# A change to a kernel

A Trainium2 kernel in raw Bass for eight cores. Each change is traced through the code before it is run; then its result is given, and at the end why.

## The kernel

This version passes the check below. Parts that the changes do not touch are left out, as marked.

~~~python
import concourse.bass as bass
from concourse import mybir
from contextlib import ExitStack
F32 = mybir.dt.float32
F32R = mybir.dt.float32r
U8 = mybir.dt.uint8
I32 = mybir.dt.int32
ALU = mybir.AluOpType
ACT = mybir.ActivationFunctionType
AX = mybir.AxisListType
CORES = 8
P = 128
SEQS, SEQ, D, DC = 64 // CORES, 64, 128, 96
TILES = SEQS * SEQ // P
# ... lines 15 to 19 left out
A0, F0, A1, F1, A2, F2, A3, F3 = PHASES = range(8)
ATTENTION = (A0, A1, A2, A3)
EXPERT = (F0, F1, F2, F3)
HEADS, DH = 16, 8
HP = HEADS // 2
# ... lines 25 to 27 left out
KEYS3 = 2 * SEQ
MASKED = 1e30
EXPERTS = {F0: 32, F1: 8, F2: 8, F3: 4}
TOP = {F0: 6, F1: 2, F2: 2, F3: 2}
SHARED = {F0: 1, F1: 2, F2: 1}
CHUNKS = {F0: 17, F1: 18, F2: 9}
ROUTED = {p: CHUNKS[p] - SHARED[p] for p in CHUNKS}
SPREADS = {F0: 16, F1: 8, F2: 8}
# ... lines 36 to 40 left out
ROUTER_AT = {F0: slice(0, 32), F1: slice(32, 40), F2: slice(40, 48), F3: slice(48, 52)}
# ... lines 42 to 46 left out
PIECES = {F0: 4, F1: 3, F2: 2}
START = {(A0, 0): 0, (A0, 1): 11, (A1, 0): 37, (A1, 1): 54, (A2, 0): 72.3, (A2, 1): 90.3, (A3, 0): 102.5, (A3, 1): 120,
         (F0, 0): 12, (F0, 1): 28, (F1, 0): 49, (F1, 1): 66, (F2, 0): 83.5, (F2, 1): 101, (F3, 0): 116.6, (F3, 1): 133}
LOOP = {(F0, 0): 17, (F0, 1): 34, (F1, 0): 51.6, (F1, 1): 69.6, (F2, 0): 90, (F2, 1): 107.5}
# ... lines 51 to 81 left out
def in_turn(*programs):
    at = [[next(program), i] for i, program in enumerate(programs)]
    while at:
        soonest = min(at)
        try:
            soonest[0] = next(programs[soonest[1]])
        except StopIteration:
            at.remove(soonest)
def build(nc, A, out):
    with ExitStack() as ctx:
        K = allocate(nc, ctx, A, out)
# ... lines 93 to 111 left out
ROUTE_STEPS = {F0: 33 - 4, F1: 18 - 2, F2: 19 - 2, F3: 24 - 2}
CA, CB, CC, CD = 4, 5, 6, 7
D_BANK, R_BANK = 2, 3
def allocate(nc, ctx, A, out):
    K = Kernel()
    K.A, K.out = A, out
    def sb(name, shape, dt=F32):
        return ctx.enter_context(nc.sbuf_tensor(name, shape, dt))
# ... lines 120 to 125 left out
    K.ln = {}
    for name, phases in (("attention", ATTENTION), ("expert", EXPERT)):
# ... lines 128 to 133 left out
        L.x_done = signal(f"{name}_x_done", per(TG, *ATTENTION) if A0 in phases else per(1, F0, F1, F2) | {F3: TG})
# ... lines 135 to 140 left out
    K.yT_a = sb("yT_attention", [P, GC])
    K.yT_f = [sb(f"yT_expert_{i}", [P, GC]) for i in range(2)]
    K.q_psum = signal("q_psum", {A0: 1, A1: 1, A2: 2})
    K.q_ready = signal("q_ready", {A0: 1, A1: 1, A2: 2})
    K.kbd_ready = signal("kbd_ready", per(TG, A0, A1))
    K.s_psum = signal("s_psum", per(TG, *ATTENTION))
    K.max_steps = signal("max_steps", {A0: TG, A1: 2 * TG, A2: TG, A3: 2 * TG})
    K.shift_ready = signal("shift_ready", per(TG, *ATTENTION))
    K.probs_ready = signal("probs_ready", per(TG, *ATTENTION))
    K.pT_psum = signal("pT_psum", per(TG, *ATTENTION))
    K.pT_ready = signal("pT_ready", per(TG, *ATTENTION))
    K.av_psum = signal("av_psum", per(TG, *ATTENTION))
    K.sum_steps = signal("sum_steps", per(TG, *ATTENTION))
    K.out_ready = signal("out_ready", per(TG, *ATTENTION))
    K.oT_psum = signal("oT_psum", per(TG, A1, A2, A3))
    K.oT_ready = signal("oT_ready", per(TG, A1, A2, A3))
    K.proj_psum = signal("proj_psum", per(TG, A1, A2, A3))
    K.bias_added = signal("bias_added", per(1, *ATTENTION) | {F3: 1})
    K.qkv_psum = signal("qkv_psum", {A3: TG})
    K.qk_raw = signal("qk_raw", {A3: TG})
    K.squares = signal("squares", {A3: TG})
    K.vlat_ready = signal("vlat_ready", {A3: TG})
    K.rms_steps = signal("rms_steps", {A3: 2 * TG})
    K.rms_ready = signal("rms_ready", {A3: TG})
    K.qk_normed = signal("qk_normed", {A3: TG})
    K.qkT_psum = signal("qkT_psum", {A3: 2})
    K.qkT_ready = signal("qkT_ready", {A3: 2})
    K.gu_psum = signal("gu_psum", CHUNKS | {F3: 2 * TG})
    K.th_ready = signal("th_ready", CHUNKS)
    K.gate_made = signal("gate_made", CHUNKS)
    K.prod_made = signal("prod_made", CHUNKS)
    K.hid_made = signal("hid_made", {F0: ROUTED[F0], F1: ROUTED[F1]})
    K.yc_made = signal("yc_made", {F2: ROUTED[F2]})
    K.c_psum = signal("c_psum", {p: SPREADS[p] // 2 for p in CHUNKS})
    K.c_ready = signal("c_ready", {p: SPREADS[p] // 2 for p in CHUNKS})
    K.down_done = signal("down_done", CHUNKS | {F3: E3})
    K.dt_ready = signal("dt_ready", per(1, *CHUNKS))
    K.outT_psum = signal("outT_psum", per(1, *CHUNKS))
    K.logits_psum = signal("logits_psum", per(1, *EXPERT))
    K.logits_ready = signal("logits_ready", {F0: 1})
    K.exp_ready = signal("exp_ready", per(1, F1, F2, F3))
    K.route_steps = signal("route_steps", ROUTE_STEPS)
    K.cw_psum = signal("cw_psum", per(1, *CHUNKS))
    K.cw_steps = signal("cw_steps", per(1, *CHUNKS))
    K.cwT_ready = signal("cwT_ready", per(1, *CHUNKS))
    K.hid_ready = signal("hid_ready", {F3: Q3})
    K.sq_ready = signal("sq_ready", {F3: TG})
    K.var_steps = signal("var_steps", {F3: TG})
    K.rinv_ready = signal("rinv_ready", {F3: TG})
    K.z_ready = signal("z_ready", {F3: TG})
    K.zT_psum = signal("zT_psum", {F3: Q3})
    K.mix_steps = signal("mix_steps", {F3: E3})
    K.onorm_steps = signal("onorm_steps", {F3: 2 * TG + 2})
    K.onorm_factors = signal("onorm_factors", {F3: 1})
    K.ctx_loaded = once("ctx_loaded")
    K.ctxT_loaded = once("ctxT_loaded")
    K.x_loaded = once("x_loaded")
    K.columns_loaded = once("columns_loaded")
    K.rows_loaded = once("rows_loaded")
    K.first_c_loaded = once("first_c_loaded")
    K.first_loaded = once("first_loaded")
    K.router_loaded = once("router_loaded")
    K.w_c_loaded = once("w_c_loaded")
    K.w_x_loaded = once("w_x_loaded")
    K.mask_loaded = once("mask_loaded")
    K.experts_loaded = {p: once(f"experts_loaded_{p}") for p in EXPERTS}
    K.stored = once("stored")
    K.ctx_steps = once("ctx_steps")
    K.ctx_factors = once("ctx_factors")
    K.ctxn_ready = once("ctxn_ready")
    K.cT_psum = once("cT_psum")
    K.cT_ready = once("cT_ready")
    K.const_steps = once("const_steps")
    K.padded = once("padded")
    K.gates_ready = once("gates_ready")
    K.rows_scaled = once("rows_scaled")
    K.fill = once("fill")
    K.sel_ready = once("sel_ready")
    K.sel_steps = once("sel_steps")
    K.maskbias = once("maskbias")
    K.k_psum, K.k_ready = once("k_psum"), once("k_ready")
    K.v_psum, K.v_ready = once("v_psum"), once("v_ready")
    K.k2_psum, K.k2_ready = once("k2_psum"), once("k2_ready")
    K.v2_psum, K.v2_ready = once("v2_psum"), once("v2_ready")
    K.k3_psum, K.k3_raw = once("k3_psum"), once("k3_raw")
    K.k3_steps, K.k3_factors, K.k3_normed = once("k3_steps"), once("k3_factors"), once("k3_normed")
    K.k3T_psum, K.k3_ready = once("k3T_psum"), once("k3_ready")
    K.v3_psum, K.v3_ready = once("v3_psum"), once("v3_ready")
    K.w3_steps = once("w3_steps")
    K.bias3_psum = once("bias3_psum")
    K.bias3_steps = once("bias3_steps")
    K.X = sb("X", [P, TILES, D])
    K.mask_words = sb("mask_words", [P, TILES, SEQ // 4], I32)
    K.mask = K.mask_words[:, :, :].bitcast(U8)
    K.ident = sb("ident", [P, P])
    K.cols = sb("cols", [P, N_COLUMNS])
    K.rows = sb("rows", [P, N_ROWS])
    K.router = sb("router", [P, 52])
    K.logit_bias3 = sb("logit_bias3", [P, E3])
    K.w_first = sb("w_first", [P, D])
    K.w_first_c = sb("w_first_c", [P, 2 * D])
    K.w_x = sb("w_x", [P, 14 * D])
    K.w_c = sb("w_c", [P, 12 * D])
    K.ctx = sb("ctx", [P, TILES, DC])
    K.ctxn = sb("ctxn", [P, TILES, DC])
    K.cT = {A0: sb("cT_first", [P, COLS]), A1: sb("ctxT", [P, COLS]), A3: sb("cT_last", [P, COLS])}
    K.cT[A2] = K.cT[A1]
    K.cstats = sb("cstats", [P, TILES, 6])
    K.cmv = sb("cmv", [P, TILES, 2])
    K.crstd = sb("crstd", [P, 2, TILES])
    K.minus_half = sb("minus_half", [P, 32])
# ... lines 252 to 254 left out
    K.sel = {F0: sb("sel_pairs", [P, 16, P], F32R), F1: sb("sel_ones", [P, 8, P], F32R)}
    K.sel[F2] = K.sel[F1]
    K.cwT = {F0: sb("cwT_32", [P, GC], F32R), F1: sb("cwT_8", [P, GC], F32R)}
    K.cwT[F2] = K.cwT[F1]
    K.diag = sb("diag", [P, HP])
    K.kT = {p: sb(f"kT_{p}", [P, TILES, 2, SEQ]) for p in (A0, A1)}
    K.vd_small = sb("vd_small", [P, 2, TILES * 2 * HP * 2 * (DH + 1)])
    K.vd = {p: K.vd_small[:, i, :].rearrange("p (t y j x) -> p t y j x", t=TILES, y=2, j=HP)
# ... lines 263 to 265 left out
    K.k3 = sb("k3", [P, TILES, 2, 2, SEQ])
# ... lines 267 to 269 left out
    raw1 = sb("raw1", [P, CHUNKS[F1] * 3 * P])
    at = CHUNKS[F2] * 3 * P
    K.raw = {F0: raw[:, :], F1: raw1[:, :], F2: raw[:, 0:at]}
# ... lines 273 to 276 left out
    K.work = sb("work", [P, 8192])
# ... lines 278 to 299 left out
class Views:
    def __init__(self):
        self.at = {}
    def take(self, place, *shape):
        n = 1
        for x in shape:
# ... lines 306 to 309 left out
        assert v.shape[1] == n, (at, n)
        names = " ".join("abcde"[:len(shape)])
        if len(shape) > 1:
            v = v.rearrange(f"p ({names}) -> p {names}", **{n: x for n, x in zip("abcde", shape)})
        return v
def carve(K, p):
    V = Views()
    a, w = K.attn, K.work
    if p in (A0, A1):
        V.pT = [V.take(a, HP, P) for _ in range(2)]
        V.kbd = [V.take(a, 2, HP, SEQ) for _ in range(2)]
        V.probs = [V.take(a, HEADS, SEQ) for _ in range(2)]
# ... lines 322 to 326 left out
    if p == A2:
# ... lines 328 to 331 left out
        V.probs = [V.take(a, PAIRS2, 2, SEQ) for _ in range(2)]
# ... lines 333 to 369 left out
def half(x):
    return slice(SEQ * x, SEQ * (x + 1))
# ... lines 372 to 379 left out
def sync_program(nc, sp, K):
# ... lines 381 to 383 left out
    def load_experts(p):
        J, n = CHUNKS[p], PIECES[p]
        for i in range(n):
            lo, hi = (x * J // n * 3 * P for x in (i, i + 1))
            sp.dma_start(K.raw[p][:, lo:hi], A[f"experts_{p}"][:, lo:hi]).then_inc(K.experts_loaded[p], 16)
# ... lines 389 to 393 left out
    sp.dma_start(K.rows[:, :], A["rows"].to_broadcast([P, N_ROWS])).then_inc(K.rows_loaded, 16)
# ... lines 395 to 400 left out
    for x in range(2):
        sp.dma_start(K.mask_words[half(x), :, :], mask[x:x + 1].to_broadcast([SEQ, TILES, SEQ // 4]))\
            .then_inc(K.mask_loaded, 16)
    load_experts(F1)
# ... lines 405 to 422 left out
def normed_vector(nc, dve, K, p, g):
# ... lines 424 to 436 left out
    dve.tensor_scalar(L.rstd[:, 0, :], L.mv[:, :, 1], a, b, ALU.mult, ALU.add).then_inc(steps.sem, steps.one())
# ... lines 438 to 443 left out
    if p == F3:
# ... lines 445 to 450 left out
        dve.tensor_scalar(w, w, EPS, None, ALU.add).then_inc(steps.sem, steps.one())
    steps.ended()
def power(nc, pool, K, out, source, ready):
    pool.tensor_tensor(out, source, K.minus_half[:, 0:source.shape[1]], ALU.pow).then_inc(ready, 1)
def normed_pool(nc, pool, K, p, g):
# ... lines 456 to 459 left out
    if p in K.bias_row:
# ... lines 461 to 464 left out
        pool.tensor_tensor(x, x, K.bias_row[p].unsqueeze(1).to_broadcast([P, TG, D]), ALU.add)\
# ... lines 466 to 470 left out
def turn_rows(nc, K, bank, source):
    for i in range(TG):
        last = nc.tensor.transpose(bank[:, i * P:(i + 1) * P], source[:, i, :], K.ident[:, :])
# ... lines 474 to 483 left out
def residual(nc, dve, K, p, g, i, t, src):
# ... lines 485 to 487 left out
    dve.scalar_tensor_tensor(out=K.X[:, t, :], in0=src, scalar=K.gates[:, p // 2:p // 2 + 1], in1=K.X[:, t, :],
                             op0=ALU.mult, op1=ALU.add).then_inc(L.x_done.sem, 1)
# ... lines 490 to 496 left out
def small_context_tensor(nc, pe, K, p, at):
    W, mm, i = K.w[p], nc.tensor.matmul, ATTENTION.index(p)
    k_bank, v_bank = ((1, 2), (3, 0))[i]
    if p == A0:
        yield at
        pe.wait_ge(K.const_steps, 3)
        pe.wait_ge(K.ctxn_ready, 1)
        for t in range(TILES):
            last = nc.tensor.transpose(K.bank[0][0:DC, t * P:(t + 1) * P], K.ctxn[:, t, :], K.ident[:, :])
# ... lines 506 to 520 left out
    for t in range(TILES):
        for y in range(2):
            for h in range(2):
                cols = slice((2 * t + y) * n, (2 * t + y + 1) * n)
                last = mm(K.bank[v_bank][half(h), cols], K.cT[p][:, t * P + y * SEQ:t * P + (y + 1) * SEQ],
                          w[:, :, h, :], start=True, stop=True)
    last.then_inc(K.v_psum, 1)
def small_context_scalar(nc, act, K, p, at):
# ... lines 529 to 546 left out
    act.wait_ge(K.fill, VD_FILLED)
# ... lines 548 to 552 left out
def keys_spread_pool(nc, pool, K, p, g, i):
# ... lines 554 to 560 left out
    for y in range(2):
        last = pool.tensor_tensor(V.kbd[i][:, y, :, :], K.kT[p][:, t, y, :].unsqueeze(1).to_broadcast([P, HP, SEQ]),
                                  K.diag[:, :].unsqueeze(2).to_broadcast([P, HP, SEQ]), ALU.mult)
    last.then_inc(K.kbd_ready.sem, 1)
S_SMALL = ((CA, CB), (CA, CB))
PT_SMALL = ((CC, CD), (CA, CB))
O_SMALL, OT_SMALL = (CC, CA), (CD, CB)
def small_tensor(nc, pe, K, p, g):
    V, W, L, at = K.v[p], K.w[p], K.ln[p], START[p, g]
    bank, mm = K.bank, nc.tensor.matmul
    def scores(i):
# ... lines 572 to 577 left out
        for y in range(2):
            for x in range(2):
                last = mm(bank[banks[x]][half(y), :], V.q[half(x), i * P + y * SEQ:i * P + (y + 1) * SEQ],
                          kbd[half(x), y, :], start=True, stop=True)
        last.then_inc(K.s_psum.sem, 1)
    def turned(i):
        pe.wait_ge(K.probs_ready.sem, K.probs_ready.value(p, g, i + 1))
        pr = V.probs[i].rearrange("p h k -> p (h k)")
        for j in range(HP):
            last = nc.tensor.transpose(bank[PT_SMALL[i][j // 4]][:, (j % 4) * P:(j % 4 + 1) * P],
                                       pr[:, j * P:(j + 1) * P], K.ident[:, :])
# ... lines 589 to 597 left out
    def output_turned(i):
        pe.wait_ge(K.out_ready.sem, K.out_ready.value(p, g, i + 1))
        nc.tensor.transpose(bank[OT_SMALL[i]][:, 0:P], V.out[:, i, :], K.ident[:, :]).then_inc(K.oT_psum.sem, 1)
# ... lines 601 to 640 left out
def small_scalar(nc, act, K, p, g):
# ... lines 642 to 646 left out
    def turned(i):
        act.wait_ge(K.pT_psum.sem, K.pT_psum.value(p, g, i + 1))
        lo, hi = PT_SMALL[i]
        act.activation(V.pT[i], K.ps[:, lo:hi + 1, :].rearrange("p b (j q) -> p (b j) q", q=P), ACT.Copy)\
# ... lines 651 to 674 left out
def small_vector(nc, dve, K, p, g):
    V, at = K.v[p], START[p, g]
    per_tile = K.max_steps.counts[p] // TG
    def scores_of(i):
        lo, hi = S_SMALL[i]
        return K.ps[:, lo:hi + 1, :].rearrange("p b (h k) -> p (b h) k", k=SEQ)
# ... lines 681 to 689 left out
    def shift(i):
        dve.wait_ge(K.max_steps.sem, K.max_steps.value(p, g, (i + 1) * per_tile))
        mxb = V.max[:, i, :].unsqueeze(2).to_broadcast([P, HEADS, SEQ])
# ... lines 693 to 697 left out
    def outputs(i):
# ... lines 699 to 702 left out
        dve.tensor_tensor(V.out[:, i, :].rearrange("p (h d) -> p h d", h=HEADS), o[:, :, 0:DH],
                          V.rsum[:, i].unsqueeze(2).to_broadcast([P, HEADS, DH]), ALU.mult).then_inc(K.out_ready.sem, 1)
# ... lines 705 to 727 left out
def l2_context_tensor(nc, pe, K):
# ... lines 729 to 737 left out
    for t in range(TILES):
        yield CONTEXT + PAIRS2 + t
        pe.wait_ge(K.k2_ready, t + 1)
        for y in range(2):
            for h in range(2):
                last = mm(K.bank[banks[t]][half(h), y * n:(y + 1) * n], c[:, t * P + y * SEQ:t * P + (y + 1) * SEQ],
# ... lines 744 to 759 left out
def l2_tensor(nc, pe, K, g):
# ... lines 761 to 768 left out
    def scores(i):
        tiled_first(nc, K, bank[S_L2[i][0]], V.q[half(0), 0, i * P:(i + 1) * P], K.k2[half(0), 0, 0:8])
        for j in range(PAIRS2):
            for h in range(2):
                for y in range(2):
                    tok = slice((TG * g + i) * P + y * SEQ, (TG * g + i) * P + (y + 1) * SEQ)
                    last = mm(bank[S_L2[i][h]][half(y), j * SEQ:(j + 1) * SEQ],
                              V.q[half(h), j, i * P + y * SEQ:i * P + (y + 1) * SEQ], K.k2[half(h), j, tok],
                              start=True, stop=True)
        last.then_inc(K.s_psum.sem, 1)
    def turned(i):
        pe.wait_ge(K.probs_ready.sem, K.probs_ready.value(p, g, i + 1))
        for j in range(PAIRS2):
            last = nc.tensor.transpose(bank[PT_L2[i]][:, j * P:(j + 1) * P],
                                       V.probs[i][:, j, :, :].rearrange("p h k -> p (h k)"), K.ident[:, :])
# ... lines 784 to 794 left out
    def output_turned(i):
        pe.wait_ge(K.out_ready.sem, K.out_ready.value(p, g, i + 1))
        for j in range(PAIRS2):
            last = nc.tensor.transpose(bank[OT_L2[i]][:, j * P:(j + 1) * P],
                                       V.out[:, i, j, :, :].rearrange("p h d -> p (h d)"), K.ident[:, :])
# ... lines 800 to 822 left out
    if g == 0:
        pe.wait_ge(K.v2_ready, TILES)
        pe.wait_ge(K.fill, FILLED)
# ... lines 826 to 870 left out
def l2_vector(nc, dve, K, g):
    p = A2
    V, at = K.v[p], START[p, g]
    def scores_of(i):
        lo, hi = S_L2[i]
        return K.ps[:, lo:hi + 1, 0:PAIRS2 * SEQ].rearrange("p h (j k) -> p h j k", k=SEQ)
# ... lines 877 to 879 left out
    def shift(i):
        dve.wait_ge(K.max_steps.sem, K.max_steps.value(p, g, i + 1))
        dve.tensor_tensor(V.probs[i].rearrange("p j h k -> p h j k"), scores_of(i),
                          V.max[:, i, :, :].unsqueeze(3).to_broadcast([P, 2, PAIRS2, SEQ]), ALU.subtract)\
            .then_inc(K.shift_ready.sem, 1)
    def outputs(i):
        dve.wait_ge(K.av_psum.sem, K.av_psum.value(p, g, i + 1))
        lo, hi = O_L2[i]
        o = K.ps[:, lo:hi + 1, 0:PAIRS2 * (DH2 + 1)].rearrange("p h (j d) -> p h j d", j=PAIRS2)
        dve.reciprocal(V.rsum[:, i], o[:, :, :, DH2]).then_inc(K.sum_steps.sem, 1)
        dve.wait_ge(K.sum_steps.sem, K.sum_steps.value(p, g, i + 1))
        dve.tensor_tensor(V.out[:, i].rearrange("p j h d -> p h j d"), o[:, :, :, 0:DH2],
                          V.rsum[:, i].unsqueeze(3).to_broadcast([P, 2, PAIRS2, DH2]), ALU.mult).then_inc(K.out_ready.sem, 1)
# ... lines 893 to 911 left out
def l3_context_tensor(nc, pe, K):
# ... lines 913 to 919 left out
    for t in range(TILES):
        for y in range(2):
            n = (2 * t + y) % 4
            last = mm(K.bank[(CC, CD)[t // 2]][half(0), n * D:(n + 1) * D], c[:, t * P + y * SEQ:t * P + (y + 1) * SEQ],
# ... lines 924 to 927 left out
    for t in range(TILES):
        last = nc.tensor.transpose(K.bank[CB][:, t * P:(t + 1) * P], K.v[A3].knormed[:, t, :], K.ident[:, :])
# ... lines 930 to 946 left out
def l3_context_vector(nc, dve, K):
# ... lines 948 to 950 left out
    dve.wait_ge(K.fill, FILLED)
    dve.tensor_scalar(K.mb[:, :, 0:SEQ], K.mask, 1.0, MASKED, ALU.subtract, ALU.mult).then_inc(K.maskbias, 1)
    yield at + 1.5
    dve.wait_ge(K.k3_raw, 2)
    dve.tensor_reduce(V.kss, V.ksq.rearrange("p t (h d) -> p (t h) d", h=2), axis=AX.X, op=ALU.add).then_inc(K.k3_steps, 1)
# ... lines 956 to 959 left out
    dve.tensor_tensor(V.knormed.rearrange("p t (h d) -> p (t h) d", h=2), V.kraw.rearrange("p t (h d) -> p (t h) d", h=2),
                      V.krms.unsqueeze(2).to_broadcast([P, 2 * TILES, DH2]), ALU.mult).then_inc(K.k3_normed, 1)
# ... lines 962 to 969 left out
def l3_tensor(nc, pe, K, g):
# ... lines 971 to 973 left out
    def projected(i):
        b = bank[QKV_L3[i]]
        mm(b[:, 0:2 * D], K.yT_a[:, i * P:(i + 1) * P], W["qk"], start=True, stop=True)
        for y in range(2):
            last = mm(b[half(1), (2 + y) * D:(3 + y) * D], K.yT_a[:, i * P + y * SEQ:i * P + (y + 1) * SEQ], W["v"],
                      start=True, stop=True)
        last.then_inc(K.qkv_psum.sem, 1)
    def scores(i):
        t = TG * g + i
        tiled_first(nc, K, bank[S_L3[i][0]], V.q[half(0), i * P:(i + 1) * P], K.k3[half(0), t, 0, 0, 0:8])
        for y in range(2):
            for h in range(2):
                last = mm(bank[S_L3[i][h]][half(y), 0:KEYS3], V.q[half(h), i * P + y * SEQ:i * P + (y + 1) * SEQ],
                          K.k3[half(h), t, y, :, :].rearrange("p c k -> p (c k)"), start=True, stop=True)
        last.then_inc(K.s_psum.sem, 1)
    def turned(i):
        pe.wait_ge(K.probs_ready.sem, K.probs_ready.value(p, g, i + 1))
        for h in range(2):
            last = nc.tensor.transpose(bank[PT_L3[i]][:, h * P:(h + 1) * P], V.probs[i][:, h, :], K.ident[:, :])
# ... lines 993 to 1001 left out
    def output_turned(i):
        pe.wait_ge(K.out_ready.sem, K.out_ready.value(p, g, i + 1))
        nc.tensor.transpose(bank[OT_L3[i]][:, 0:P], V.out[:, i].rearrange("p h d -> p (h d)"), K.ident[:, :])\
# ... lines 1005 to 1020 left out
    for x in range(2):
        for i in range(TG):
            last = nc.tensor.transpose(bank[(CC, CD)[x]][:, i * P:(i + 1) * P], V.normed[:, x, i, :], K.ident[:, :])
# ... lines 1024 to 1036 left out
    if g == 0:
        pe.wait_ge(K.v3_ready, 1)
        pe.wait_ge(K.fill, FILLED)
# ... lines 1040 to 1104 left out
def l3_vector(nc, dve, K, g):
    p = A3
    V, at = K.v[p], START[p, g]
    def square_means(i):
        dve.wait_ge(K.squares.sem, K.squares.value(p, g, i + 1))
        steps = Steps(K.rms_steps, p, g, 2 * i)
        dve.tensor_reduce(V.ss[:, i, :], V.sq[:, i, :, :].rearrange("p c (h d) -> p (c h) d", h=2), axis=AX.X,
                          op=ALU.add).then_inc(steps.sem, steps.one())
        dve.wait_ge(steps.sem, steps.value())
        dve.tensor_scalar(V.ss[:, i, :], V.ss[:, i, :], 1.0 / DH2, 1e-16, ALU.mult, ALU.max).then_inc(steps.sem, steps.one())
    def rms_normed(i):
        dve.wait_ge(K.rms_ready.sem, K.rms_ready.value(p, g, i + 1))
        dve.wait_ge(K.qk_raw.sem, K.qk_raw.value(p, g, i + 1))
        dve.tensor_tensor(V.normed[:, :, i, :].rearrange("p c (h d) -> p c h d", h=2),
                          V.raw[:, i, :, :].rearrange("p c (h d) -> p c h d", h=2),
                          V.rms[:, i, :].rearrange("p (c h) -> p c h", c=2).unsqueeze(3).to_broadcast([P, 2, 2, DH2]),
                          ALU.mult).then_inc(K.qk_normed.sem, 1)
    def shift(i):
        steps = Steps(K.max_steps, p, g, 2 * i)
        lo, hi = S_L3[i]
# ... lines 1125 to 1127 left out
        dve.tensor_tensor(pr, K.ps[:, lo:hi + 1, 0:KEYS3], K.mb[:, TG * g + i, :].unsqueeze(1).to_broadcast([P, 2, KEYS3]),
                          ALU.add).then_inc(steps.sem, steps.one())
# ... lines 1130 to 1134 left out
        dve.tensor_tensor(pr, pr, mx.unsqueeze(2).to_broadcast([P, 2, KEYS3]), ALU.subtract).then_inc(K.shift_ready.sem, 1)
    def outputs(i):
# ... lines 1137 to 1140 left out
        dve.tensor_tensor(V.out[:, i], o[:, :, 0:DH2], V.rsum[:, i].unsqueeze(2).to_broadcast([P, 2, DH2]),
# ... lines 1142 to 1160 left out
def expert_of(p, j):
    r = j - SHARED[p]
    return r // 2 if p == F1 else r
# ... lines 1164 to 1169 left out
def down_at(p, g, j):
    L, J = LOOP[p, g], CHUNKS[p]
# ... lines 1172 to 1174 left out
def spread_at(p, g, r):
    first, each = {F0: (5.0, 0.35), F1: (4.5, 0.6), F2: (-0.6, 0.5)}[p]
# ... lines 1177 to 1185 left out
def experts_front_tensor(nc, pe, K, p, g):
# ... lines 1187 to 1205 left out
    for i in range(TG):
        last = nc.tensor.transpose(r_bank[0:cw.shape[2], i * P:(i + 1) * P], cw[:, i, :], K.ident[:, :])
    last.then_inc(K.cw_psum.sem, 1)
    if p == F0 and g == 0:
        pe.wait_ge(K.sel_ready, 2)
    for k in range(SPREADS[p] // 2):
# ... lines 1212 to 1216 left out
        for x in range(2):
            last = mm(r_bank[:, x * GC:(x + 1) * GC], K.sel[p][:, 2 * k + x, :], K.cwT[p][:, :], start=True, stop=True)
# ... lines 1219 to 1236 left out
def experts_down_tensor(nc, pe, K, p, g):
    V, L, J, SH = K.v[p], K.ln[p], CHUNKS[p], SHARED[p]
# ... lines 1239 to 1251 left out
    for i in range(TG):
        last = nc.tensor.transpose(d_bank[:, i * P:(i + 1) * P], V.dt[:, i * P:(i + 1) * P], K.ident[:, :])
# ... lines 1254 to 1278 left out
def experts_scalar(nc, act, K, p, g):
    V, J = K.v[p], CHUNKS[p]
# ... lines 1281 to 1310 left out
def experts_vector(nc, dve, K, p, g):
    V, L, J = K.v[p], K.ln[p], CHUNKS[p]
    for j in range(J):
# ... lines 1314 to 1317 left out
        dve.scalar_tensor_tensor(out=V.gate[n % 2], in0=V.th[n % 2], scalar=1.0, in1=bank[:, 0:GC], op0=ALU.add,
# ... lines 1319 to 1329 left out
    dve.tensor_tensor(x, K.bank[D_BANK][:, 0:GC], x, ALU.add).then_inc(L.x_done.sem, 1)
R1_STEPS = {F1: 5, F2: 3, F3: 4}
ROUTE_PARTS = {F0: 8, F1: 3, F2: 1, F3: 1}
def route_views(K, p):
# ... lines 1334 to 1337 left out
    def take(*shape):
        nonlocal at
        n = 1
        for x in shape:
# ... lines 1342 to 1344 left out
        assert at <= tile.shape[1]
        if len(shape) > 1:
            v = v.rearrange("p (a b) -> p a b", a=shape[0])
# ... lines 1348 to 1354 left out
    R.best, R.tmp, R.d, R.e, R.sel, R.cw = (take(TG, n) for n in (8, E, E, E, E, E))
# ... lines 1356 to 1361 left out
def top_marks(nc, dve, R, steps, out, values, threshold, E):
    thr = threshold.to_broadcast([P, TG, E])
    dve.tensor_tensor(out, values, thr, ALU.is_gt).then_inc(steps.sem, steps.one())
    dve.tensor_tensor(flat(R.equal, E), values, thr, ALU.is_equal).then_inc(steps.sem, steps.one())
    dve.wait_ge(steps.sem, steps.value())
    dve.tensor_reduce(R.n, out, axis=AX.X, op=ALU.add).then_inc(steps.sem, steps.one())
def top_ranks(nc, dve, R, steps, E):
    one_row = "p t e -> p (t e)"
    dve.tensor_tensor_scan(flat(R.rank, E).rearrange(one_row), R.resets[E].rearrange(one_row),
                           flat(R.equal, E).rearrange(one_row), 0.0, ALU.mult, ALU.add).then_inc(steps.sem, steps.one())
    dve.wait_ge(steps.sem, steps.value())
def top_pick(nc, dve, R, steps, out, E, k):
    tmp = R.tmp[:, :, 0:E]
    dve.tensor_tensor(tmp, flat(R.rank, E), R.n.to_broadcast([P, TG, E]), ALU.add).then_inc(steps.sem, steps.one())
    dve.wait_ge(steps.sem, steps.value())
    dve.scalar_tensor_tensor(out=tmp, in0=tmp, scalar=float(k), in1=flat(R.equal, E), op0=ALU.is_le,
                             op1=ALU.mult).then_inc(steps.sem, steps.one())
    dve.wait_ge(steps.sem, steps.value())
    dve.tensor_tensor(out, out, tmp, ALU.add).then_inc(steps.sem, steps.one())
    dve.wait_ge(steps.sem, steps.value())
def best8(nc, dve, R, steps, values):
    dve.wait_ge(steps.sem, steps.value())
    dve.tensor_copy(R.touch, values[:, :, 0:1]).then_inc(steps.sem, steps.one())
    for t in range(TG):
        dve.max(R.best[:, t, :], values[:, t, :]).then_inc(steps.sem, steps.one())
    dve.wait_ge(steps.sem, steps.value())
def route_first(nc, dve, K, p, g, steps, bank):
    R = route_views(K, p)
    if p == F0:
        return
    dve.wait_ge(K.logits_psum.sem, K.logits_psum.value(p, g, 1))
    n = EXPERTS[p]
    lg = bank[:, 0:TG * n].rearrange("p (t e) -> p t e", t=TG)
    if p == F1:
        dve.tensor_tensor(R.score, lg, K.ebias1.unsqueeze(1).to_broadcast([P, TG, 8]), ALU.add).then_inc(steps.sem, steps.one())
        best8(nc, dve, R, steps, R.score)
        dve.tensor_tensor(R.d, R.score, R.best[:, :, 0:1].to_broadcast([P, TG, 8]), ALU.subtract).then_inc(steps.sem, steps.one())
    elif p == F2:
        dve.tensor_copy(R.score, lg).then_inc(steps.sem, steps.one())
        dve.wait_ge(steps.sem, steps.value())
        dve.tensor_reduce(R.sum, R.score, axis=AX.X, op=ALU.max).then_inc(steps.sem, steps.one())
        dve.wait_ge(steps.sem, steps.value())
        dve.tensor_tensor(R.d, R.score, R.sum.to_broadcast([P, TG, 8]), ALU.subtract).then_inc(steps.sem, steps.one())
    else:
        L = K.ln[F3]
        dve.wait_ge(L.factors.sem, L.factors.value(p, g, 2))
        r2 = L.rstd[:, 3, :].unsqueeze(2)
        dve.tensor_tensor(R.tmp[:, :, 0:4], lg, r2.to_broadcast([P, TG, 4]), ALU.mult).then_inc(steps.sem, steps.one())
        dve.wait_ge(steps.sem, steps.value())
        dve.tensor_tensor(R.score[:, :, 0:4], R.tmp[:, :, 0:4], K.logit_bias3[:, :].unsqueeze(1).to_broadcast([P, TG, 4]),
                          ALU.add).then_inc(steps.sem, steps.one())
        dve.wait_ge(steps.sem, steps.value())
        dve.tensor_reduce(R.sum, R.score, axis=AX.X, op=ALU.max).then_inc(steps.sem, steps.one())
        dve.wait_ge(steps.sem, steps.value())
        dve.tensor_tensor(R.d, R.score, R.sum.to_broadcast([P, TG, 8]), ALU.subtract).then_inc(steps.sem, steps.one())
    assert steps.n == R1_STEPS[p]
def route_second(nc, dve, K, p, g, steps, part):
    R = route_views(K, p)
    E, k = R.E, TOP[p]
    def over_sum(out, values, extra, scale):
        dve.tensor_reduce(R.sum, values, axis=AX.X, op=ALU.add).then_inc(steps.sem, steps.one())
        dve.wait_ge(steps.sem, steps.value())
        if extra:
            dve.tensor_scalar(R.sum, R.sum, extra, None, ALU.add).then_inc(steps.sem, steps.one())
            dve.wait_ge(steps.sem, steps.value())
        dve.reciprocal(R.inv, R.sum).then_inc(steps.sem, steps.one())
        dve.wait_ge(steps.sem, steps.value())
# ... lines 1429 to 1434 stand in the diff
        dve.tensor_tensor(R.biased, R.score, K.ebias0.unsqueeze(1).to_broadcast([P, TG, 32]), ALU.add).then_inc(steps.sem, steps.one())
        dve.wait_ge(steps.sem, steps.value())
        dve.tensor_reduce(R.group.rearrange("p t g -> p (t g)"), R.biased.rearrange("p t (g e) -> p (t g) e", e=4),
                          axis=AX.X, op=ALU.max).then_inc(steps.sem, steps.one())
    elif p == F0 and part == 1:
        best8(nc, dve, R, steps, R.group)
        top_marks(nc, dve, R, steps, R.gsel, R.group, R.best[:, :, 3:4], 8)
    elif p == F0 and part == 2:
        top_ranks(nc, dve, R, steps, 8)
        top_pick(nc, dve, R, steps, R.gsel, 8, 4)
    elif p == F0 and part == 3:
        dve.tensor_tensor(R.masked.rearrange("p t (g e) -> p (t g) e", e=4), R.biased.rearrange("p t (g e) -> p (t g) e", e=4),
                          R.gsel.rearrange("p t g -> p (t g)").unsqueeze(2).to_broadcast([P, TG * 8, 4]),
                          ALU.mult).then_inc(steps.sem, steps.one())
        best8(nc, dve, R, steps, R.masked)
    elif p == F0 and part == 4:
        top_marks(nc, dve, R, steps, R.sel, R.masked, R.best[:, :, k - 1:k], 32)
    elif p == F0 and part == 5:
        top_ranks(nc, dve, R, steps, 32)
    elif p == F0 and part == 6:
        top_pick(nc, dve, R, steps, R.sel, 32, k)
        dve.tensor_tensor(R.d, R.score, R.sel, ALU.mult).then_inc(steps.sem, steps.one())
    elif p == F0:
        dve.wait_ge(steps.sem, steps.value())
        over_sum(R.cw, R.d, 1e-20, 2.5)
    elif p == F1 and part == 0:
        top_marks(nc, dve, R, steps, R.sel, R.score, R.best[:, :, k - 1:k], 8)
    elif p == F1 and part == 1:
        top_ranks(nc, dve, R, steps, 8)
        top_pick(nc, dve, R, steps, R.sel, 8, k)
    elif p == F1:
        dve.wait_ge(K.exp_ready.sem, K.exp_ready.value(p, g, 1))
        dve.tensor_tensor(R.tmp, R.e, R.sel, ALU.mult).then_inc(steps.sem, steps.one())
        dve.wait_ge(steps.sem, steps.value())
        over_sum(R.cw, R.tmp, 0.0, 1.0)
    else:
        dve.wait_ge(K.exp_ready.sem, K.exp_ready.value(p, g, 1))
        over_sum(R.masked, R.e, 0.0, 1.0)
        best8(nc, dve, R, steps, R.masked)
        top_marks(nc, dve, R, steps, R.sel, R.masked, R.best[:, :, k - 1:k], 8)
        top_ranks(nc, dve, R, steps, 8)
        top_pick(nc, dve, R, steps, R.sel, 8, k)
        if p == F2:
            dve.tensor_tensor(R.cw, R.masked, R.sel, ALU.mult).then_inc(steps.sem, steps.one())
        else:
            dve.tensor_tensor(R.biased, R.masked, R.sel, ALU.mult).then_inc(steps.sem, steps.one())
            dve.wait_ge(steps.sem, steps.value())
            over_sum(K.v[p].cw, R.biased, 1e-8, 1.0)
    if part == ROUTE_PARTS[p] - 1:
        steps.ended()
def experts_front_vector(nc, dve, K, p, g):
    at = START[p, g]
    steps = Steps(K.route_steps, p, g)
    r_bank = K.bank[R_BANK]
    if p != F0:
        yield at + 2.7
        route_first(nc, dve, K, p, g, steps, r_bank)
    parts = ROUTE_PARTS[p]
    over = spread_at(p, g, 0) - 1.0 - (at + 2.9)
    for part in range(parts):
        yield at + 2.9 + over * part / parts
        route_second(nc, dve, K, p, g, steps, part)
    yield spread_at(p, g, 0) - 0.5
    E = 32 if p == F0 else 8
    cwT = K.cwT[p]
    dve.wait_ge(K.cw_psum.sem, K.cw_psum.value(p, g, 1))
    dve.tensor_copy(cwT[0:E, :], r_bank[0:E, 0:GC]).then_inc(K.cw_steps.sem, 1)
    dve.wait_ge(K.cw_steps.sem, K.cw_steps.value(p, g, 1))
    dve.tensor_tensor(cwT[32:32 + E, :], r_bank[0:E, 0:GC], cwT[0:E, :].bitcast(F32), ALU.subtract)\
        .then_inc(K.cwT_ready.sem, 1)
H3_BANKS, T3_BANKS, D3_BANKS = ((0, 1), (D_BANK, R_BANK)), (1, D_BANK), (R_BANK, 0)
W3_PREPARED = 4
def hidden3(K, i, e):
    return K.bank[H3_BANKS[i][e // 2]][:, (e % 2) * HID3:(e % 2 + 1) * HID3]
def l3_experts_tensor(nc, pe, K, g):
    p = F3
    V, L, at, yT = K.v[p], K.ln[p], START[p, g], K.yT_f[turn(p, g) % 2]
    mm, bank = nc.tensor.matmul, K.bank
    def up(i):
        for x in range(2):
            mm(bank[H3_BANKS[i][x]], yT[:, i * P:(i + 1) * P],
               K.w1[:, 2 * x:2 * x + 2, :].rearrange("p e h -> p (e h)"), start=True, stop=True).then_inc(K.gu_psum.sem, 1)
    if g == 0:
        yield at + 0.5
        pe.wait_ge(K.c_ready.sem, K.c_ready.ended(F2, 1))
        pe.wait_ge(K.w3_steps, W3_PREPARED)
        mm(bank[R_BANK][:, 0:E3], K.rn_b[:, :], K.rcol[F3], start=True, stop=True).then_inc(K.bias3_psum, 1)
    yield at + 1.8
    if g:
        pe.wait_ge(L.x_done.sem, L.x_done.ended(F3, 0))
    else:
        pe.wait_ge(K.bias3_steps, 2)
    pe.wait_ge(L.y_ready.sem, L.y_ready.value(p, g, 1))
    turn_rows(nc, K, bank[R_BANK], L.yt).then_inc(L.yT_psum.sem, 1)
    yield at + 2.4
    pe.wait_ge(L.yT_ready.sem, L.yT_ready.value(p, g, 1))
    if g == 0:
        pe.wait_ge(K.prod_made.sem, K.prod_made.ended(F2, 1))
    for i in range(TG):
        last = mm(bank[R_BANK][:, i * E3:(i + 1) * E3], yT[:, i * P:(i + 1) * P], K.rcol[p], start=True, stop=True)
    last.then_inc(K.logits_psum.sem, 1)
    up(0)
    yield at + 3.3
    if g == 0:
        pe.wait_ge(L.x_done.sem, L.x_done.ended(F2, 1))
    pe.wait_ge(K.route_steps.sem, K.route_steps.value(p, g, 1))
    up(1)
    for q in range(Q3 + 2):
        if q < Q3:
            yield at + 6.8 + 0.5 * q
            if q == 0:
                pe.wait_ge(K.z_ready.sem, K.z_ready.value(p, g, TG))
            if q >= 2:
                pe.wait_ge(K.hid_ready.sem, K.hid_ready.value(p, g, q - 1))
            for i in range(TG):
                last = nc.tensor.transpose(bank[T3_BANKS[q % 2]][:, i * P:(i + 1) * P], V.z[:, i, q * P:(q + 1) * P],
                                           K.ident[:, :])
            last.then_inc(K.zT_psum.sem, 1)
        if q >= 3 and q % 2:
            e = (q - 3) // 2
            yield at + 6.85 + 0.5 * q
# ... lines 1556 to 1588 left out
def l3_experts_prepare(nc, dve, K):
# ... lines 1590 to 1592 left out
    dve.tensor_reduce(K.wmean[:, :], w1, axis=AX.X, op=ALU.add).then_inc(K.w3_steps, 1)
# ... lines 1594 to 1598 left out
    dve.tensor_tensor(w1, w1, K.wmean[:, :].unsqueeze(2).to_broadcast([P, E3, HID3]), ALU.subtract).then_inc(K.w3_steps, 1)
    yield 76.6
    dve.tensor_copy(K.rn_b[:, :], K.col["rn_b"].to_broadcast([P, P])).then_inc(K.w3_steps, 1)
def l3_experts_vector(nc, dve, K, g):
# ... lines 1603 to 1605 left out
    def variance(i):
        dve.wait_ge(K.sq_ready.sem, K.sq_ready.value(p, g, i + 1))
        dve.tensor_scalar(V.var[:, i, :], V.ss[:, i, :], 1.0 / HID3, EPS, ALU.mult, ALU.add)\
# ... lines 1609 to 1615 left out
    def mix(e):
# ... lines 1617 to 1619 left out
        for i in range(TG):
# ... lines 1621 to 1623 left out
            else:
                last = dve.scalar_tensor_tensor(out=V.mixed[:, i, :], in0=out, scalar=c, in1=V.mixed[:, i, :],
                                                op0=ALU.mult, op1=ALU.add)
        last.then_inc(K.mix_steps.sem, 1)
    if g == 0:
        yield at + 0.8
        dve.wait_ge(K.bias3_psum, 1)
        dve.tensor_copy(K.logit_bias3[:, :], K.bank[R_BANK][:, 0:E3]).then_inc(K.bias3_steps, 1)
        dve.tensor_scalar(K.rcol[F3], K.rcol[F3], K.col["rn_g"], None, ALU.mult).then_inc(K.bias3_steps, 1)
    yield at + 3.0
    route_first(nc, dve, K, p, g, steps, K.bank[R_BANK])
    yield at + 3.9
    variance(0)
    yield at + 4.8
    normed(0)
    yield at + 5.0
    variance(1)
    yield at + 5.9
    normed(1)
    yield at + 6.4
    route_second(nc, dve, K, p, g, steps, 0)
    for e in range(E3):
        yield at + 9.0 + e
        if e == 0:
            dve.wait_ge(steps.sem, steps.value())
        mix(e)
    yield at + 12.4
    dve.wait_ge(K.mix_steps.sem, K.mix_steps.value(p, g, E3))
    o = Steps(K.onorm_steps, p, g)
    for i in range(TG):
        dve.bn_stats(V.ostats[:, i, :], V.mixed[:, i, :]).then_inc(o.sem, o.one())
    dve.wait_ge(o.sem, o.value())
    for i in range(TG):
        dve.bn_aggr(V.omv[:, i, :], V.ostats[:, i, :]).then_inc(o.sem, o.one())
    dve.wait_ge(o.sem, o.value())
    dve.tensor_scalar(V.orstd[:, 0, :], V.omv[:, :, 1], 1.0, EPS, ALU.mult, ALU.add).then_inc(o.sem, o.one())
    for i in range(TG):
        last = dve.scalar_tensor_tensor(out=V.onorm[:, i, :], in0=V.mixed[:, i, :], scalar=V.omv[:, i, 0:1],
                                        in1=K.row["on_g"], op0=ALU.subtract, op1=ALU.mult)
    last.then_inc(o.sem, o.one())
    o.ended()
    yield at + 13.8
    dve.wait_ge(o.sem, o.value())
    dve.wait_ge(K.bias_added.sem, K.bias_added.value(p, g, 1))
    dve.wait_ge(K.onorm_factors.sem, K.onorm_factors.value(p, g, 1))
    for i, t in enumerate(tiles(g)):
        dve.scalar_tensor_tensor(out=K.X[:, t, :], in0=V.onorm[:, i, :], scalar=V.orstd[:, 1, i:i + 1], in1=K.X[:, t, :],
                                 op0=ALU.mult, op1=ALU.add).then_inc(L.x_done.sem, 1)
def l3_experts_pool(nc, pool, K, g):
    p = F3
    V, at = K.v[p], START[p, g]
    for i in range(TG):
        yield at + (4.2, 5.3)[i]
        pool.wait_ge(K.var_steps.sem, K.var_steps.value(p, g, i + 1))
        power(nc, pool, K, V.rinv[:, i, :], V.var[:, i, :], K.rinv_ready.sem)
    yield at + 13
    pool.wait_ge(K.onorm_steps.sem, K.onorm_steps.value(p, g, 2 * TG + 1))
    power(nc, pool, K, V.orstd[:, 1, :], V.orstd[:, 0, :], K.onorm_factors.sem)
VD_FILLED, FILLED = 3, 8
def constants_pool(nc, pool, K):
    yield -20
    pool.memset(K.ident[:, :], 0.0).then_inc(K.const_steps, 1)
    pool.memset(K.minus_half[:, :], -0.5).then_inc(K.const_steps, 1)
    pool.wait_ge(K.const_steps, 2)
    pool.affine_select(out=K.ident[:, :], in_=K.ident[:, :], compare_op=ALU.not_equal, fill=1.0, base=0,
                       pattern=[[-1, P]], channel_multiplier=1).then_inc(K.const_steps, 1)
    yield -10
# ... lines 1691 to 1697 stand in the diff
        for p in (A0, A1):
            last = pool.memset(K.vd[p][half(h), :, :, :, h * (DH + 1) + DH].rearrange("p t y j -> p (t y) j"), 1.0)
    last.then_inc(K.fill, 1)
    yield -6
    for y in range(2):
        dg = K.diag[half(y), :]
        pool.affine_select(out=dg, in_=dg, compare_op=ALU.is_ge, fill=0.0, base=0,
                           pattern=[[-DH, HP]], channel_multiplier=1).then_inc(K.fill, 1)
    pool.wait_ge(K.fill, 5)
    for y in range(2):
        dg = K.diag[half(y), :]
        pool.affine_select(out=dg, in_=dg, compare_op=ALU.is_ge, fill=0.0, base=DH - 1,
                           pattern=[[DH, HP]], channel_multiplier=-1).then_inc(K.fill, 1)
    pool.wait_ge(K.fill, 7)
    yield 7
# ... lines 1713 to 1744 stand in the diff
    dve.wait_ge(K.ctx_loaded, 16)
    for t in range(TILES):
        dve.bn_stats(K.cstats[:, t, :], K.ctx[:, t, :]).then_inc(steps.sem, steps.one())
    dve.wait_ge(steps.sem, steps.value())
    for t in range(TILES):
        dve.bn_aggr(K.cmv[:, t, :], K.cstats[:, t, :]).then_inc(steps.sem, steps.one())
    dve.wait_ge(steps.sem, steps.value())
    dve.tensor_scalar(K.crstd[:, 0, :], K.cmv[:, :, 1], 1.0, EPS, ALU.mult, ALU.add).then_inc(steps.sem, steps.one())
    yield -7
    dve.wait_ge(K.ctx_factors, 1)
    for t in range(TILES):
        last = dve.tensor_scalar(K.ctxn[:, t, :], K.ctx[:, t, :], K.cmv[:, t, 0:1], K.crstd[:, 1, t:t + 1],
                                 ALU.subtract, ALU.mult)
    last.then_inc(K.ctxn_ready, 1)
def padded_vector(nc, dve, K):
# ... lines 1760 to 1765 stand in the diff
    for p in ATTENTION:
        row = K.bias_row[p]
        dve.tensor_scalar(row, row, K.gates[:, p // 2:p // 2 + 1], None, ALU.mult)
    out = K.rows[:, 4 * D:6 * D]
    dve.tensor_scalar(out, out, K.gates[:, 7:8], None, ALU.mult).then_inc(K.rows_scaled, 1)
def gates_scalar(nc, act, K):
    yield 2.8
    act.wait_ge(K.rows_loaded, 16)
# ... lines 1774 to 1780 stand in the diff
            *(experts_pool(nc, pool, K, p, g) for p in E for g in G), *(l3_experts_pool(nc, pool, K, g) for g in G))
def scalar_program(nc, act, K):
    E, G = (F0, F1, F2), range(GROUPS)
    in_turn(small_context_scalar(nc, act, K, A0, -6), gates_scalar(nc, act, K), small_context_scalar(nc, act, K, A1, 5),
            *(small_scalar(nc, act, K, p, g) for p in (A0, A1) for g in G),
            l2_context_scalar(nc, act, K), *(l2_scalar(nc, act, K, g) for g in G),
            l3_context_scalar(nc, act, K), *(l3_scalar(nc, act, K, g) for g in G),
            *(experts_front_scalar(nc, act, K, p, g) for p in E for g in G),
# ... lines 1789 to 1795 stand in the diff
            l3_context_vector(nc, dve, K), *(l3_vector(nc, dve, K, g) for g in G),
            *(experts_front_vector(nc, dve, K, p, g) for p in E for g in G),
            *(experts_vector(nc, dve, K, p, g) for p in E for g in G),
            l3_experts_prepare(nc, dve, K), *(l3_experts_vector(nc, dve, K, g) for g in G))
def tensor_program(nc, pe, K):
    E, G = (F0, F1, F2), range(GROUPS)
    in_turn(small_context_tensor(nc, pe, K, A0, -6), small_context_tensor(nc, pe, K, A1, 5),
            *(small_tensor(nc, pe, K, p, g) for p in (A0, A1) for g in G),
            l2_context_tensor(nc, pe, K), *(l2_tensor(nc, pe, K, g) for g in G),
            l3_context_tensor(nc, pe, K), *(l3_tensor(nc, pe, K, g) for g in G),
            *(experts_front_tensor(nc, pe, K, p, g) for p in E for g in G),
            *(experts_up_tensor(nc, pe, K, p, g) for p in E for g in G),
            *(experts_down_tensor(nc, pe, K, p, g) for p in E for g in G), *(l3_experts_tensor(nc, pe, K, g) for g in G))
def kernel(**inputs):
    import numpy as np
    import concourse.bacc as bacc
    from concourse.bass_utils import run_bass_kernel_spmd
    I = {n: np.asarray(a) for n, a in inputs.items()}
    cat = np.concatenate
    def tall(a):
        a = a.reshape(a.shape[0], -1)
        return a if a.shape[0] == P else cat([a, np.zeros((P - a.shape[0], a.shape[1]), a.dtype)])
    def by_chunk(gate, up, down):
        return np.stack([gate, up, down], 1).transpose(2, 0, 1, 3).reshape(P, -1)
    def pairs(w):
        e, i, h = w.shape
        return w.reshape(e // 2, 2 * i, h).transpose(0, 2, 1)
    def halves(w):
        e, h, n = w.shape
        return w.reshape(e, h, n // P, P).transpose(0, 2, 1, 3).reshape(-1, h, P)
    gu, dn = I["L0_ffn_experts_gate_up"], I["L0_ffn_experts_down"]
    n = dn.shape[2]
    shared = {
        "experts_1": by_chunk(cat([I["L0_ffn_shared_gate_w"].T[None], pairs(gu[:, :n])]),
                              cat([I["L0_ffn_shared_up_w"].T[None], pairs(gu[:, n:])]),
                              cat([I["L0_ffn_shared_down_w"].T[None], pairs(dn.transpose(0, 2, 1)).transpose(0, 2, 1)])),
        "experts_3": by_chunk(cat([halves(I["L1_ffn_sw1"]), halves(I["L1_ffn_w1"])]),
                              cat([halves(I["L1_ffn_sw3"]), halves(I["L1_ffn_w3"])]),
                              cat([I["L1_ffn_sw2"].reshape(-1, P, D), I["L1_ffn_w2"].reshape(-1, P, D)])),
        "experts_5": by_chunk(cat([I["L2_ffn_w1s"], I["L2_ffn_w1"]]), cat([I["L2_ffn_w3s"], I["L2_ffn_w3"]]),
                              cat([I["L2_ffn_w2s"], I["L2_ffn_w2"]])),
        "experts_up_3": I["L3_ffn_w1"].transpose(1, 0, 2),
        "experts_down_3": I["L3_ffn_w2"].reshape(Q3, P, D).transpose(1, 0, 2),
        "router": cat([I["L0_ffn_gate_weight"], I["L1_ffn_router_w"], I["L2_ffn_gate_w"], I["L3_ffn_router_w"]]).T,
        "w_first": I["L0_xattn_q_w"],
        "w_first_c": cat([I["L0_xattn_k_w"], I["L0_xattn_v_w"]], 1),
        "w_x": cat([I["L1_xattn_Wq"], I["L1_xattn_Wo"], I["L2_xattn_Wq"],
                    I["L2_xattn_Wo"].reshape(PAIRS2, P, D).transpose(1, 0, 2).reshape(P, -1),
                    I["L3_xattn_Wlkv"][D:].T, I["L3_xattn_Wq"].T, I["L3_xattn_Wlkv"][:D].T, I["L3_xattn_Wo"].T], 1),
        "w_c": cat([I["L1_xattn_Wk"], I["L1_xattn_Wv"], I["L2_xattn_Wk"], I["L2_xattn_Wv"], I["L3_xattn_Wkv"].T], 1),
        "columns": cat([tall(I[f"L0_xattn_{n}"]) for n in COLUMNS[:6]] + [tall(I[f"L1_xattn_{n}"]) for n in COLUMNS[6:9]]
                       + [tall(I[f"L3_xattn_{n}"]) for n in COLUMNS[9:13]] + [tall(I[f"L3_ffn_{n}"]) for n in COLUMNS[13:15]]
                       + [tall(cat([I[f"L3_xattn_{n}"]] * 2)) for n in COLUMNS[15:17]]
                       + [I[f"L3_ffn_{n}"].reshape(Q3, P).T for n in ("ln_g", "ln_b")], 1),
        "rows": cat([I["L0_xattn_v_b"], I["L1_xattn_bo"], I["L2_xattn_bo"], I["L3_xattn_bo"], I["L3_ffn_on_g"],
                     I["L3_ffn_on_b"], I["L0_ffn_e_score_correction_bias"], I["L1_ffn_experts_bias"], I["g_xattn"],
                     I["g_ffn"]])[None],
    }
    maps = []
    for c in range(CORES):
        own = slice(c * SEQS, (c + 1) * SEQS)
        ctx = I["ctx_768"][own].reshape(TILES, P, DC)
        maps.append(shared | {
            "x": I["x"][own].reshape(TILES, P, D).transpose(1, 0, 2), "ctx": ctx.transpose(1, 0, 2),
            "ctxT": ctx.reshape(COLS, DC).T,
# ... lines 1861 to 1864 left out
    args = {n[3:]: nc.dram_tensor(n, a.shape, mybir.dt.from_np(a.dtype), kind="ExternalInput").ap()
            for n, a in maps[0].items()}
    out = nc.dram_tensor("out", (SEQS, SEQ, D), F32, kind="ExternalOutput").ap()
# ... lines 1868 to 1870 left out
~~~

## The check

Each version is built for the chip and then run in the instruction-level simulator with its race detector on. The run must end, and the outputs must be finite and agree with the reference within bounds. A version can fail by a data race, a semaphore race, a deadlock, NaN or inf, wrong values, a read of memory that it has not written, or a refusal by the build. The simulator fills memory that was never written with NaN and refuses most reads of bytes that still belong to an earlier tile.

## Change 1, to the kernel above

~~~diff
--- before.py
+++ after.py
@@ -1429,6 +1429,8 @@
         dve.scalar_tensor_tensor(out=out, in0=values, scalar=scale, in1=R.inv.to_broadcast([P, TG, E]),
                                  op0=ALU.mult, op1=ALU.mult).then_inc(steps.sem, steps.one())
     if p == F0 and part == 0:
+        if g == 0:
+            dve.wait_ge(K.sel_steps, 2)
         dve.wait_ge(K.logits_ready.sem, K.logits_ready.value(p, g, 1))
         dve.tensor_scalar(R.score, R.score, 0.5, 0.5, ALU.mult, ALU.add).then_inc(steps.sem, steps.one())
         dve.wait_ge(steps.sem, steps.value())
@@ -1691,7 +1693,6 @@
     pool.wait_ge(K.ctx_steps, 2 * TILES + 1)
     power(nc, pool, K, K.crstd[:, 1, :], K.crstd[:, 0, :], K.ctx_factors)
     yield -8
-    pool.memset(K.vd_small[:, :, :], 0.0).then_inc(K.fill, 1)
     pool.memset(K.diag[:, :], 1.0).then_inc(K.fill, 1)
     pool.wait_ge(K.fill, 2)
     for h in range(2):
@@ -1713,32 +1714,23 @@
     pool.memset(K.vd[A2][:, :, :, :, DH2].rearrange("p t y j -> p (t y) j"), 1.0)
     pool.memset(K.vd[A3][:, :, :, :, DH2].rearrange("p t y h -> p (t y) h"), 1.0)
     pool.memset(K.mb[:, :, SEQ:KEYS3], 0.0).then_inc(K.fill, 1)
-def selectors_pool(nc, pool, K):
-    yield 2
-    raws = {F0: K.work[:, 0:16 * P].rearrange("p (a n) -> p a n", a=16),
-            F1: K.work[:, 16 * P:24 * P].rearrange("p (a n) -> p a n", a=8)}
-    pool.memset(K.work[:, 0:24 * P], 0.0).then_inc(K.sel_steps, 1)
-    pool.memset(K.cwT[F1][:, :].bitcast(F32), 0.0)
-    pool.memset(K.cwT[F0][:, :].bitcast(F32), 0.0)
+def resets_pool(nc, pool, K):
+    yield 3
     R = route_views(K, F0)
     for ones in R.resets.values():
         pool.memset(ones, 1.0)
     pool.memset(K.score3[:, :, :], -MASKED).then_inc(K.sel_steps, 1)
-    pool.wait_ge(K.sel_steps, 2)
+    pool.wait_ge(K.sel_steps, 1)
     for ones in R.resets.values():
         last = pool.memset(ones[:, :, 0:1], 0.0)
     last.then_inc(K.sel_steps, 1)
-    pool.wait_ge(K.sel_steps, 3)
-    for lo in (0, 32):
-        v = raws[F0][lo:lo + 32].rearrange("p a (m i) -> p a m i", m=2)
-        pool.affine_select(out=v, in_=v, compare_op=ALU.not_equal, fill=1.0, base=0,
-                           pattern=[[-2, 16], [-1, 2], [0, SEQ]], channel_multiplier=1).then_inc(K.sel_steps, 1)
-        v = raws[F1][lo:lo + 32]
-        pool.affine_select(out=v, in_=v, compare_op=ALU.not_equal, fill=1.0, base=0,
-                           pattern=[[-1, 8], [0, P]], channel_multiplier=1).then_inc(K.sel_steps, 1)
-    pool.wait_ge(K.sel_steps, 7)
-    for p in (F0, F1):
-        pool.tensor_copy(K.sel[p][:, :, :], raws[p]).then_inc(K.sel_ready, 1)
+def selectors_vector(nc, dve, K):
+    yield 5.7
+    dve.wait_ge(K.const_steps, 3)
+    for p, n in ((F0, 32), (F1, 8)):
+        out = K.sel[p][:, :, :].rearrange("p a m -> p (a m)").rearrange("p (e i) -> p e i", e=n)
+        high, low = (K.ident[:, x:x + n].unsqueeze(2).to_broadcast([P, n, out.shape[2]]) for x in (0, 32))
+        dve.tensor_tensor(out, high, low, ALU.add).then_inc(K.sel_ready, 1)
 def context_normed_vector(nc, dve, K):
     steps = Once(K.ctx_steps)
     yield -12
@@ -1760,6 +1752,9 @@
     yield -20
     for tile in (K.w_first_c, K.cT[A0], K.cT[A1], K.cT[A3], K.w_c):
         dve.memset(tile[DC:P, :], 0.0).then_inc(K.padded, 1)
+    dve.memset(K.vd_small[:, :, :], 0.0).then_inc(K.fill, 1)
+    for p in (F1, F0):
+        dve.memset(K.cwT[p][:, :].bitcast(F32), 0.0)
 def rows_scaled_vector(nc, dve, K):
     yield 3.5
     dve.wait_ge(K.gates_ready, 1)
@@ -1774,7 +1769,7 @@
     act.activation(K.gates, K.gates, ACT.Tanh).then_inc(K.gates_ready, 1)
 def pool_program(nc, pool, K):
     E, G = (F0, F1, F2), range(GROUPS)
-    in_turn(constants_pool(nc, pool, K), selectors_pool(nc, pool, K),
+    in_turn(constants_pool(nc, pool, K), resets_pool(nc, pool, K),
             *(normed_pool(nc, pool, K, p, g) for p in PHASES for g in G),
             *(keys_spread_pool(nc, pool, K, p, g, i) for p in (A0, A1) for g in G for i in range(TG)),
             l3_context_pool(nc, pool, K), *(l3_pool(nc, pool, K, g) for g in G),
@@ -1789,7 +1784,7 @@
             *(experts_scalar(nc, act, K, p, g) for p in E for g in G), *(l3_experts_scalar(nc, act, K, g) for g in G))
 def vector_program(nc, dve, K):
     E, G = (F0, F1, F2), range(GROUPS)
-    in_turn(padded_vector(nc, dve, K), context_normed_vector(nc, dve, K), rows_scaled_vector(nc, dve, K),
+    in_turn(padded_vector(nc, dve, K), context_normed_vector(nc, dve, K), rows_scaled_vector(nc, dve, K), selectors_vector(nc, dve, K),
             *(normed_vector(nc, dve, K, p, g) for p in PHASES for g in G),
             *(small_vector(nc, dve, K, p, g) for p in (A0, A1) for g in G),
             *(l2_vector(nc, dve, K, g) for g in G),
~~~

### Trace

1. Inventory of the diff.
- `route_second`, F0 part 0, g == 0: a new DVE wait, `K.sel_steps` at 2.
- `constants_pool`: the Pool memset of `K.vd_small`, with one `K.fill` increment, is removed.
- `selectors_pool` becomes `resets_pool`. The memsets of `K.work[:, 0:3072]` and both `K.cwT` tiles, the four affine selects and the two copies into `K.sel` go. `resets` and `score3` remain, with new `sel_steps` counts.
- New `selectors_vector`: DVE waits `const_steps` 3, writes `K.sel[F0]` and `K.sel[F1]` from `K.ident`, one `sel_ready` increment each.
- `padded_vector`: DVE memsets `K.vd_small` (increments `K.fill`) and both `K.cwT` tiles (no increment).
- `pool_program` and `vector_program` list the new generators.

2. The counts of `K.fill`. Is the wait at 2 still exact now that two engines increment? Before that wait there are exactly two increments: DVE `dve.memset(K.vd_small[:, :, :], 0.0).then_inc(K.fill, 1)` and Pool `pool.memset(K.diag[:, :], 1.0).then_inc(K.fill, 1)`. Every later increment is issued by Pool after `pool.wait_ge(K.fill, 2)`. In either arrival order, 2 needs both. Then the ones of `vd` give 3, two selects give 4 and 5, `wait_ge(K.fill, 5)`, two more give 6 and 7, `wait_ge(K.fill, 7)`, and the `K.mb` memset gives 8. `VD_FILLED, FILLED = 3, 8` still match. No partial set of different increments can satisfy a wait.

3. Data under `vd_small`. Size per partition is 2 * (4*2*8*2*9) = 2304 fp32. The Pool writes of 1.0 into `K.vd[p]` follow the wait at 2, hence the DVE zeroing. The scalar side has `act.wait_ge(K.fill, VD_FILLED)`, value 3, reached only after the ones, which follow the zeroing. DVE issues the memset at time -20 in its first generator with no wait before it, so Pool cannot be held for ever by it. Ordered.

4. The selector values. Old F0: the fill of 1.0 lands where `p - 2a - m == 0`, with p counted from `lo`, for `lo` 0 and 32. So block e = 2a + m, 64 columns wide, has ones in rows e and 32 + e. New F0: `sel` flattened is 16*128 = 2048 columns, split with e=32 into i=64. Block 0 is a=0, columns 0..63; block 1 is a=0, columns 64..127; block 31 is a=15, m=1. `high` is `ident[:, 0:32]`, nonzero at p = e; `low` is `ident[:, 32:64]`, nonzero at p = 32 + e. Their sum for e=0 has ones in rows 0 and 32; for e=17, rows 17 and 49; for e=31, rows 31 and 63. Rows 64..127 are zero, as the old memset left them.

5. F1: 8*128 = 1024 columns, e=8, i=128. Block e takes `ident` columns e and 32+e, so rows e and 32+e. The old select with `[[-1, 8], [0, P]]` gives the same in each 32-row slice. The values 0 and 1 are exact in float32r.

6. Legality of these adds. Both inputs are SBUF fp32 views starting at partition 0, shape [P, n, i] with a zero step last; output has the same shape. The two inputs share a quadrant, so the Vector hazard that the Trainium skill describes in "VectorE: DVE Perf Modes" for inputs starting in different quadrants does not arise. An F32R output from a DVE `tensor_tensor` is already formed by the write of `cwT[32:32 + E, :]`. Both rearrangements join or split contiguous dims.

7. Who has written `K.ident`? Pool: memsets to 2, wait, then the affine select gives `const_steps` 3. The new `dve.wait_ge(K.const_steps, 3)` covers it and all are Pool increments at -20. Readers of `K.sel`: PE waits `sel_ready` 2 in F0 g 0. DVE gives exactly 1 and 2, and later uses on PE, F1 and F2, follow in its queue. `selectors_vector` runs at 5.7, before the F0 front at 12, so the DVE queue does not place the producer behind a wait that depends on it.

8. `K.cwT` zeroing. Could PE read rows outside 0..E-1 and 32..32+E-1 before they are zeroed? The memsets have no increment but sit on DVE at -20, and `cwT_ready` comes from a much later DVE operation. Between them DVE waits on its own later increments, such as `dve.wait_ge(steps.sem, steps.value())` in `context_normed_vector` after `bn_stats`. The Trainium skill says in "PSUM — Partial Sum Buffer" that the Vector queue is strict FIFO, and in "VectorE: DVE Perf Modes" that a held next op starts only when the pipe is empty; those intervening waits on later operations cover the gap. The later writes of rows 0..E-1 come behind the same waits. F2 shares F1's tile. Every row PE reads holds a number, through the `bitcast(F32)` form used before.

9. `sel_steps` in `resets_pool`. The ones memsets and then `score3` give 1; Pool waits 1; the `[:, :, 0:1]` memsets follow and the last gives 2. Can a Q7 core reorder ones against zeros? "GPSIMD Engine Reference" says core k serves the same 16 partitions of every instruction and moves on after finishing its own share; here the order comes from `pool.wait_ge(K.sel_steps, 1)`, as the `score3` completion comes after every core's share of the ones memsets. Only two increments exist in printed code.

10. Consumers of `resets`. The first is `top_ranks` in F0 part 2 of g 0; part 0 of g 0 waits 2 first. F1, F2 and F3 routing comes later on the same DVE queue, and so does any use of `score3`, whose memset is step 1 of the same count. Pool issues these at 3 and needs nothing from the F0 front, so the new wait cannot close a cycle.

11. Removed uses of `K.work`. Was its zeroing load-bearing? It covered 3072 of 8192 columns and the affine selects then put ones in it, so a reader expecting zeros there would already be wrong. Dropping the writer removes ordering needs and creates none. The carving of `work` is in left-out lines; nothing printed reads it unwritten. Other waits on `sel_steps`, if any, are also in left-out lines.

12. Route step counts: the added wait makes no increment, so `ROUTE_STEPS` and `steps.ended()` are unaffected.

13. Weighing. Selector contents agree, the `fill` and `sel_steps` counts are exact, and no cycle appears. The riskiest new access is the cross-engine zeroing of `vd_small` ahead of Pool's ones, closed by `pool.wait_ge(K.fill, 2)`, which needs the DVE increment. Next is the unsignalled `cwT` memset, closed by DVE's own later waits before `cwT_ready`. The forecast is that the version passes.

Verdict before the run: it passes the check (chance of passing: 88 in 100).

### Result

The version passed the check. It also gave the right result on a Trainium2 chip.

## Why change 1 passed

A near version deadlocked:

~~~text
DeadlockException: Deadlock detected!
simulate(): machine quiescent with 38 timeline(s) still parked — deadlock:
  core 0 I-1007: parked on SemWait { wait: SyncWait { sync_type: semaphore, id: 191, ant_name: Some("sel_steps"), wait_mode: sem_ge_imm, wait_value: Some(2), wait_reg: None }, receive_overhead_ns: 7 }
[cut]
~~~

From that version to this one:

~~~diff
--- before.py
+++ after.py
@@ -1430,4 +1430,6 @@
                                  op0=ALU.mult, op1=ALU.mult).then_inc(steps.sem, steps.one())
     if p == F0 and part == 0:
+        if g == 0:
+            dve.wait_ge(K.sel_steps, 2)
         dve.wait_ge(K.logits_ready.sem, K.logits_ready.value(p, g, 1))
         dve.tensor_scalar(R.score, R.score, 0.5, 0.5, ALU.mult, ALU.add).then_inc(steps.sem, steps.one())
@@ -1487,6 +1489,4 @@
     steps = Steps(K.route_steps, p, g)
     r_bank = K.bank[R_BANK]
-    if p == F0 and g == 0:
-        dve.wait_ge(K.sel_steps, 2)
     if p != F0:
         yield at + 2.7
~~~

The easiest place to break is where the new `dve.wait_ge(K.sel_steps, 2)` enters the DVE queue. `in_turn` starts with `next(program)` on every generator, so code before a generator's first `yield` is emitted at once, ahead of all timed work. This rule comes from the code.

For F0, the first `yield` of `experts_front_vector` is `yield at + 2.9 + over * part / parts`. The near version put the wait above it, so DVE got the wait before `context_normed_vector` issued its statistics and before `padded_vector` issued its `K.vd_small` memset. Pool must pass `pool.wait_ge(K.ctx_steps, 2 * TILES + 1)`, value 9, and `pool.wait_ge(K.fill, 2)` before `resets_pool` at 3. Both need those DVE instructions, so DVE and Pool wait on each other.

The message agrees: I-1007 is parked on `sel_steps` at 2. It names no engine, but DVE is likely, as the printed Pool code waits on this semaphore only at 1.

Here the wait stands in `route_second`, called after the yield at START 12 + 2.9 = 14.9. The DVE work that Pool needs is queued earlier, and the wait still precedes the first use of `R.resets` in part 2.

The trace in hindsight. The forecast was right. Step 10 decided the new wait, but only by what Pool needs. It never tested when `in_turn` emits the wait, which is the risk the near version met; step 13 likewise ranks `vd_small` first.

Step 11 is false: "a reader expecting zeros there would already be wrong". The selects put ones only in rows 0..63, and rows 64..127 of the 3072 columns stayed zero, as step 4 itself says.

Step 11 rested on the left-out carving of `K.work`, and step 3's "no wait before it" on unprinted generator openings. The pass settles in the simulator the doubts over `K.work`, the `fill` counts and the `cwT` zeroing; the chip run gave the right result.

To carry over. When a wait is added to a generator scheduled by `in_turn`, check whether it stands before the first `yield`: there it is emitted at the head of the engine's queue, ahead of work that its own producer may need.
